# A change to a kernel

A Trainium2 kernel in raw Bass. Each change is traced through the code before it is run; then its result is given, and at the end why.

## The inputs

From the reference program:

~~~python
kernel_name = 'mk_prb_d1_jaxref_r2_d10c29'
_drawn_inputs = setup_inputs
def setup_inputs(seed: int=0):
    np.random.seed(seed)
    _w = jnp.asarray
    def _L0_attn_setup():
        import jax, jax.numpy as jnp
        import numpy as np
        B, S, D, H = (4, 1024, 512, 16)
        HD = D // H
        key = jax.random.key(seed)
        ks = jax.random.split(key, 5)
        s = 1.0 / np.sqrt(D)
        return {'x': jax.random.normal(ks[0], (B, S, D), dtype=jnp.float32), 'W_attn': jax.random.normal(ks[1], (D, 3 * D), dtype=jnp.float32) * s, 'b_attn': jnp.zeros((3 * D,), dtype=jnp.float32), 'W_proj': jax.random.normal(ks[2], (D, D), dtype=jnp.float32) * s, 'b_proj': jnp.zeros((D,), dtype=jnp.float32)}
    _L0_attn_in = _L0_attn_setup()
    def _L0_ffn_setup():
        import jax, jax.numpy as jnp
        import numpy as np
        BLOCK = 16
        _GRID = jnp.array([0.0, 0.5, 1.0, 1.5, 2.0, 3.0, 4.0, 6.0], dtype=jnp.float32)
        _MID = jnp.array([0.25, 0.75, 1.25, 1.75, 2.5, 3.5, 5.0], dtype=jnp.float32)
        def fp4_quant_dequant(x):
            shape = x.shape
            xb = x.reshape(shape[:-1] + (shape[-1] // BLOCK, BLOCK))
            scale = jnp.max(jnp.abs(xb), axis=-1, keepdims=True) / 6.0
            scale = jnp.maximum(scale, jnp.float32(1e-12))
            xn = xb / scale
            idx = jnp.searchsorted(_MID, jnp.abs(xn))
            q = _GRID[idx] * jnp.sign(xn) * scale
            return q.reshape(shape)
        def fp4_linear(x, w):
            xq = fp4_quant_dequant(x)
            wq = fp4_quant_dequant(w)
            return jnp.einsum('bsk,nk->bsn', xq, wq)
        key = jax.random.key(seed)
        k1, k2, k3, k4 = jax.random.split(key, 4)
        H, I = (512, 1408)
        x = jax.random.normal(k1, (4, 2048, H), dtype=jnp.float32)
        w_gate = jax.random.normal(k2, (I, H), dtype=jnp.float32) * 0.02
        w_up = jax.random.normal(k3, (I, H), dtype=jnp.float32) * 0.02
        w_down = jax.random.normal(k4, (H, I), dtype=jnp.float32) * 0.02
        return {'x': x, 'w_gate': w_gate, 'w_up': w_up, 'w_down': w_down}
    _L0_ffn_in = _L0_ffn_setup()
    _d = {'L0_attn_x': _L0_attn_in['x'], 'L0_attn_W_attn': _L0_attn_in['W_attn'], 'L0_attn_b_attn': _L0_attn_in['b_attn'], 'L0_attn_W_proj': _L0_attn_in['W_proj'], 'L0_attn_b_proj': _L0_attn_in['b_proj'], 'L0_ffn_w_gate': _L0_ffn_in['w_gate'], 'L0_ffn_w_up': _L0_ffn_in['w_up'], 'L0_ffn_w_down': _L0_ffn_in['w_down']}
    _x0 = _d['L0_attn_x']
    _d['L0_attn_x'] = jax.random.normal(jax.random.fold_in(jax.random.key(seed), 1), (8, 1024, 512), dtype=_x0.dtype)
    del _x0
    return _d
def setup_inputs(seed=0):
    import zlib
    import numpy as np
    out = dict(_drawn_inputs(seed))
    spreads = {'L0_attn_b_attn': (0.0, 0.1), 'L0_attn_b_proj': (0.0, 0.1)}
    factors = {}
    for name, (base, spread) in spreads.items():
        noise = np.random.default_rng([zlib.crc32(name.encode()), seed]).standard_normal(out[name].shape)
        drawn = base * np.exp(spread * noise) if base else spread * noise
        out[name] = jnp.asarray(drawn.astype(out[name].dtype))
    for name, factor in factors.items():
        out[name] = (out[name] * factor).astype(out[name].dtype)
    return out
~~~

## The kernel

This version passes the check below. Parts that the changes do not touch are left out, as marked.

~~~python
from contextlib import ExitStack
import concourse.bass as bass
from concourse import mybir
P = 128
ALU = mybir.AluOpType
ACT = mybir.ActivationFunctionType
AX = mybir.AxisListType
F32 = mybir.dt.float32
F32R = mybir.dt.float32r
BF16 = mybir.dt.bfloat16
HEADS = 16
EPS = 1e-5
MASKED = -1e30
BLK = 16
ROUND = float(2 ** 22)
TIE = 1.0 - 2.0 ** -24
MIN_SCALE = 1e-12
def attention(nc, x, w_attn, b_attn, w_proj, b_proj, qk_scratch, ones_scratch, inv_scratch, acc, norm_stats):
    B, S, D = x.shape
    HD = D // HEADS
    KC = D // P
    ST = S // P
    HG = P // HD
    G = HEADS // HG
    PAIRS = HEADS // 2
    HP = 2 * HD
    QC = 512
    NQ = S // QC
    PER = QC // P
    NQK = 2 * G * NQ
    SCALE = float(HD) ** -0.5
    KS = 3 * HD
    KM = KS + 2
    UNITS = [(c, kt, max(0, kt * P - c * QC)) for c in reversed(range(NQ)) for kt in range((c + 1) * PER)]
    NU = len(UNITS)
    ENDS = [i + 1 for i, (c, kt, _) in enumerate(UNITS) if kt == (c + 1) * PER - 1]
    ST_RING, PT_RING, SLOTS, XR = 3, 3, 4, 4
    TILES = 2 * ST
    TILE = [(h, q) for h in range(2) for t in range(ST // 2) for q in (ST - 1 - t, t)]
    SHARE = [2 if off == 0 else 1 if off < QC - P else 0 for _, _, off in UNITS]
    M_UNIT = ENDS[0] - 1
    EARLY = sum(SHARE[M_UNIT + 1:])
    INV_UNIT = 3
    assert sum(SHARE) == TILES and SHARE[M_UNIT] == 0
    def beside(p, u):
        first = TILES + EARLY + p * TILES + sum(SHARE[:u])
        return [divmod(n, TILES) for n in range(first, first + SHARE[u]) if n < PAIRS * TILES]
    AHEAD = 2 * NQ
    QK = [(g, r, c) for c in range(NQ) for g in range(AHEAD // 2) for r in range(2)]
    QK += [(g, r, c) for g in range(AHEAD // 2, G) for r in range(2) for c in range(NQ)]
    GROUP0 = max(i for i, (g, _, _) in enumerate(QK) if g == 0) + 1
    OUT = [*range(ST // 2, ST), *range(ST // 2)]
    PROJ = """QK0 QK1 QK2 T4 QK3 T5 V0 T6 V1 T7 V2 QK4 QK5 V3 QK6 V4 QK7 V5
              QK8 QK9 QK10 QK11 QK12 QK13 QK14 QK15 V6 V7""".split()
    PROJ = [(use.rstrip("0123456789"), int(use.lstrip("TQKV"))) for use in PROJ]
    DENSE = PROJ + [("N", t) for t in range(XR)] + [("P", k) for k in range(ST)]
    DN = {use: i for i, use in enumerate(DENSE)}
    ND = len(DENSE)
    assert NQ == 2 and XR == PER and AHEAD == ST - XR and len(QK) == NQK and len(PROJ) == NQK + ST + ST - XR
    assert ND % 2 == 0 and XR % 2 == 0 and (PAIRS * NU * 2) % ST_RING == 0 and (PAIRS * NU) % PT_RING == 0
    with ExitStack() as ctx:
        def sb(name, shape, dt=F32):
            return ctx.enter_context(nc.sbuf_tensor(name, shape, dt))
        def sem(name):
            return ctx.enter_context(nc.semaphore(name))
        wa = sb("wa", [P, 2, KC, 3 * D], F32R)
        wp = sb("wp", [P, KC, D])
# ... lines 68 to 70 left out
        xs = sb("xs", [P, XR, D])
        st6 = sb("st6", [P, 2, 6])
        mv = sb("mv", [P, ST, 2])
        arena = sb("arena", [P, 2, KC, S], F32R)
# ... lines 75 to 80 left out
        yt = sb("yt", [P, G, S])
        ysum = sb("ysum", [P, NQ, QC])
# ... lines 83 to 85 left out
        ob = sb("ob", [P, 2, D])
        ident = sb("ident", [P, P])
# ... lines 88 to 92 left out
        ps_dense = ctx.enter_context(nc.psum_tensor("ps_dense", [P, 2, 512], F32))
        ps_s = ctx.enter_context(nc.psum_tensor("ps_s", [P, S], F32))
        ps_st = ctx.enter_context(nc.psum_tensor("ps_st", [P, ST_RING, 512], F32))
        ps_y = ctx.enter_context(nc.psum_tensor("ps_y", [P, QC], F32))
# ... lines 97 to 102 left out
        x_in = [sem(f"a_x_in{i}") for i in range(XR)]
        bn_part = sem("a_bn_part")
        bn_tile = sem("a_bn_tile")
        var_eps = sem("a_var_eps")
        rstd = sem("a_rstd")
        normed = sem("a_normed")
        kept = sem("a_kept")
        d_full = sem("a_d_full")
        t_hi, t_lo = sem("a_t_hi"), sem("a_t_lo")
        qk_hi, qk_lo = sem("a_qk_hi"), sem("a_qk_lo")
        qk_out = [sem(f"a_qk_out{i}") for i in range(2)]
        v_done = sem("a_v_done")
# ... lines 115 to 121 left out
        st_exp = sem("a_st_exp")
        pv_done = sem("a_pv_done")
        y_copy = sem("a_y_copy")
# ... lines 125 to 128 left out
        last_inverted = sem("a_last_inverted")
        last_in = [sem(f"a_last_in{n}") for n in range(NQ)]
        y_div = sem("a_y_div")
        res_in = [sem(f"a_res_in{i}") for i in range(2)]
        o_res = sem("a_o_res")
        o_sum = sem("a_o_sum")
        o_out = [sem(f"a_o_out{i}") for i in range(2)]
        ONE = 1
        LOOPED = [*x_in, bn_part, bn_tile, var_eps, rstd, normed, kept, d_full, t_hi, t_lo, qk_hi, qk_lo, *qk_out,
                  v_done, *stack_in, s_full, s_max, m_full, m_hi, m_lo, m_in, st_full, st_exp, pv_done, y_copy, den_in, inverted,
                  last_inverted, *last_in, inv_out, inv_in, y_div, *res_in, o_res, o_sum, *o_out]
        DMA = 16
        LOADS = 7
        LOADS_AFTER = {6: 4, 7: 3, 9: 1, 11: 1, 12: 1, 13: 1, 14: 1}
        flat_pt = pt[:, :, :, :].rearrange("p r h n -> p (r h n)")
        def w_stage(k):
            return flat_pt[:, (k % 2) * 3 * D:(k % 2 + 1) * 3 * D]
        def stack(p):
            s = p % SLOTS
            return stack01[:, s] if s < 2 else arena[:, s - 2]
        def bank(kind, i):
            return ps_dense[:, DN[kind, i] % 2]
        def v_ones(t, p, h):
            first = (t * PAIRS + p) * 3 * HD + h * HP
            return v[:, first:first + HP]
        def y_rows(p, h):
            first = (p + h) % 2 * HP
            return (first, first + HD, first) if h == 0 else (first, first, first + HD)
        def over_heads():
            return stage[:, 0].rearrange("p a n -> p (a n)")
        def scores_bank(p, n):
            return ps_s[:, :] if p == 0 or n % 2 == 0 else ps_dense[:, 0]
        def y_bank(n):
            return ps_dense[:, 1] if n == 0 else ps_y[:, :]
        def filled(eng, b, kind, i, final=False):
            eng.wait_ge(d_full, b * ND + (ONE + XR + DN[kind, i] + 1 - (XR if final else 0)))
        X_BANK = [t % 2 if t < XR else DN["T", t] % 2 for t in range(ST)]
        HALVES = [(use, half) for use in PROJ for half in (0, 1)][-3 - TILES:-3]
        FIRST = {half: n for n, half in enumerate(HALVES)}
        NEEDS = {("QK", i): (c + 1) * PER for i, (_, _, c) in enumerate(QK)}
        NEEDS.update({("V", t): t + 1 for t in range(ST)})
        def batches(eng, body):
            with eng.Fori(0, B - 1) as b:
                body(b, False)
            body(B - 1, True)
        block = ctx.enter_context(nc.Block())
        @block.sync
        def _(sp):
# ... lines 177 to 180 left out
            rows = w_proj.rearrange("(k p) n -> p k n", p=P)
            sp.dma_start(wp[HD:P], rows[0:P - HD]).then_inc(b_load, DMA)
            sp.dma_start(wp[0:HD], rows[P - HD:P]).then_inc(b_load, DMA)
            sp.dma_start(bqk[:, :], b_attn[0:2 * D].rearrange("(g p) -> p g", p=P),
                         allow_slow_non_contiguous=True).then_inc(b_load, DMA)
# ... lines 186 to 192 left out
            def load_x(b, t):
                sp.wait_ge(t_hi, ONE + b * ST + max(t - XR + 1, 0))
                sp.dma_start(xs[:, t % XR], x[b, t * P:(t + 1) * P, :]).then_inc(x_in[t % XR], DMA)
# ... lines 196 to 200 left out
                def stack_loads(p):
                    g, o = p * 2 // HG, p * 2 % HG * HD
                    loads = [(stack(p)[j * HD:(j + 1) * HD, 2 * r:2 * r + 2],
                              qk_scratch[r, part, g, o:o + HP].rearrange("(h d) n -> d h n", h=2))
                             for r, parts in ((0, (0, 1, 0)), (1, (0, 0, 1))) for j, part in enumerate(parts)]
                    loads.append((stack(p)[KS:KM, 2:4], ones_scratch.unsqueeze(1).to_broadcast([2, 2, S])))
                    return [(p, *load) for load in loads]
                def load(p, dst, src):
                    sp.dma_start(dst.bitcast(F32), src).then_inc(stack_in[p % SLOTS], DMA)
                def maxima(p):
                    sp.wait_ge(m_lo, ONE + b * PAIRS + p + 1)
                    for j in range(2):
                        sp.dma_start(stack(p)[KS + j:KS + j + 1, 0:2].rearrange("o h (t n) -> o h t n", t=ST).bitcast(F32),
                                     mr[:, j].bitcast(F32)).then_inc(m_in, DMA)
# ... lines 215 to 238 left out
                def invert(p):
                    sp.wait_ge(y_copy, ONE + b * PAIRS * NQ + (p + 1) * NQ)
                    for h in range(2):
                        for n in range(NQ):
                            first = (h * S + UNITS[ENDS[n] - 1][0] * QC) // den.shape[1]
                            sp.dma_start(den[first:first + QC // den.shape[1], :],
                                         ysum[y_rows(p, h)[2]:y_rows(p, h)[2] + 1, n].rearrange("o (a k) -> o a k", k=den.shape[1]))\
                              .then_inc(den_in, DMA)
                    sp.wait_ge(inverted, ONE + b * (PAIRS - 1) + p + 1)
                    sp.dma_start(inv_scratch.rearrange("h (a k) -> (h a) k", k=den.shape[1]), inv[:, :]).then_inc(inv_out, DMA)
                    sp.wait_ge(inv_out, ONE + b * (PAIRS - 1) * DMA + (p + 1) * DMA)
                    for h in range(2):
                        sp.dma_start(over_heads()[y_rows(p, h)[1]:y_rows(p, h)[1] + HD].bitcast(F32),
                                     inv_scratch[h:h + 1, :].to_broadcast([HD, S])).then_inc(inv_in, DMA)
# ... lines 253 to 273 left out
        def _(pool):
# ... lines 275 to 289 left out
            def inv_std(b, t):
                pool.wait_ge(bn_tile, ONE + b * ST + t + 1)
                nc.gpsimd.tensor_tensor(mv[:, t, 1:2], mv[:, t, 1:2], eps[:, :], ALU.add).then_inc(var_eps, 1)
                pool.wait_ge(var_eps, ONE + b * ST + t + 1)
                nc.gpsimd.tensor_tensor(mv[:, t, 1:2], mv[:, t, 1:2], mhalf[:, :], ALU.pow).then_inc(rstd, 1)
            for t in range(XR):
                inv_std(0, t)
            def body(b, final):
                for t in range(XR, ST):
                    inv_std(b, t)
                def x_and_bias(t):
                    pool.wait_ge(res_in[t % 2], ONE + b * (ST // 2) * DMA + (t // 2 + 1) * DMA)
                    nc.gpsimd.tensor_tensor(res[:, t % 2], res[:, t % 2], bp[:, :], ALU.add).then_inc(o_res, 1)
                for t in range(2):
                    x_and_bias(t)
                pool.wait_ge(o_res, ONE + b * ST + 2)
                for p in range(PAIRS):
                    for n in range(NQ):
                        c = UNITS[ENDS[n] - 1][0]
                        cols = slice(c * QC, (c + 1) * QC)
                        if p == PAIRS - 1:
                            pool.wait_ge(last_in[n], ONE + b * 2 * DMA + 2 * DMA)
                        elif n == 0:
                            pool.wait_ge(inv_in, ONE + b * (PAIRS - 1) * 2 * DMA + (p + 1) * 2 * DMA)
                        for h in range(2):
                            rows = slice(y_rows(p, h)[1], y_rows(p, h)[1] + HD)
                            nc.gpsimd.tensor_tensor(yt[rows, p * 2 // HG, cols], ysum[rows, n],
                                                    over_heads()[rows, cols].bitcast(F32), ALU.mult).then_inc(y_div, 1)
                    if p == PAIRS - 3 and not final:
                        pool.wait_ge(y_div, ONE + b * PAIRS * NQ * 2 + (p + 1) * NQ * 2)
                        for t in range(XR):
                            inv_std(b + 1, t)
                        pool.wait_ge(rstd, ONE + (b + 1) * ST + XR)
                pool.wait_ge(y_div, ONE + b * PAIRS * NQ * 2 + PAIRS * NQ * 2)
                for t in range(2, ST):
                    x_and_bias(t)
            batches(pool, body)
        @block.vector
        def _(dve):
# ... lines 329 to 333 left out
            def stats(b, t):
                dve.wait_ge(x_in[t % XR], ONE + b * (ST // XR) * DMA + (t // XR + 1) * DMA)
                nc.vector.bn_stats(st6[:, t % 2], xs[:, t % XR]).then_inc(bn_part, 1)
                if t == 0:
                    dve.wait_ge(kept, ONE + b)
                dve.wait_ge(bn_part, ONE + b * ST + t + 1)
                nc.vector.memset(carrier[:, :], 0.0)
                nc.vector.bn_aggr(mv[:, t], st6[:, t % 2]).then_inc(bn_tile, 1)
            def norm(b, t):
                dve.wait_ge(rstd, ONE + b * ST + t + 1)
                nc.vector.tensor_scalar(xs[:, t % XR], xs[:, t % XR], mv[:, t, 0:1], mv[:, t, 1:2],
                                        ALU.subtract, ALU.mult).then_inc(normed, 1)
            def low_of_x(b, t):
                dve.wait_ge(t_hi, ONE + b * ST + t + 1)
                cols = slice(t * P, (t + 1) * P)
                nc.vector.tensor_tensor(arena[:, 1, :, cols], ps_dense[:, X_BANK[t]].rearrange("p (k n) -> p k n", k=KC),
                                        arena[:, 0, :, cols].bitcast(F32), ALU.subtract).then_inc(t_lo, 1)
            for t in range(XR):
                stats(0, t)
# ... lines 353 to 356 left out
            def body(b, final):
                def row_max(p, n):
                    h, q = TILE[n]
                    dve.wait_ge(s_full, ONE + b * PAIRS * TILES + p * TILES + n + 1)
                    nc.vector.tensor_reduce(mx[:, h * ST + q:h * ST + q + 1], scores_bank(p, n)[:, 0:(q + 1) * P], axis=AX.X,
                                            op=ALU.max, negate=True).then_inc(s_max, 1)
                def split_max(p):
                    dve.wait_ge(m_full, ONE + b * PAIRS + p + 1)
                    dve.wait_ge(m_in, ONE + b * PAIRS * 2 * DMA + p * 2 * DMA)
                    nc.vector.tensor_copy(mr[:, 0], ps_s[0:TILES, 0:P]).then_inc(m_hi, 1)
                    dve.wait_ge(m_hi, ONE + b * PAIRS + p + 1)
                    nc.vector.tensor_tensor(mr[:, 1], ps_s[0:TILES, 0:P], mr[:, 0].bitcast(F32),
                                            ALU.subtract).then_inc(m_lo, 1)
                def leave(p, n):
                    dve.wait_ge(y_div, ONE + b * PAIRS * NQ * 2 + max((p - 1) * NQ * 2 + (n + 1) * 2, 0))
                    dve.wait_ge(pv_done, ONE + b * PAIRS * NU + p * NU + ENDS[n])
                    nc.vector.tensor_copy(ysum[:, n], y_bank(n)).then_inc(y_copy, 1)
                def invert_last(n):
                    dve.wait_ge(o_out[n], ONE + b * (ST // 2) * DMA)
                    dve.wait_ge(y_copy, ONE + b * PAIRS * NQ + (PAIRS - 1) * NQ + n + 1)
                    nc.vector.reciprocal(ob[:, n], ysum[:, n]).then_inc(last_inverted, 1)
                def invert(p):
                    dve.wait_ge(den_in, ONE + b * (PAIRS - 1) * 2 * NQ * DMA + (p + 1) * 2 * NQ * DMA)
                    nc.vector.reciprocal(inv[:, :], den[:, :]).then_inc(inverted, 1)
                def add(k):
                    if k >= 2:
                        dve.wait_ge(o_out[k % 2], ONE + b * (ST // 2) * DMA + (k // 2) * DMA)
                    if k == 1:
                        dve.wait_ge(y_div, ONE + b * PAIRS * NQ * 2 + PAIRS * NQ * 2)
                    dve.wait_ge(o_res, ONE + b * ST + k + 1)
                    filled(dve, b, "P", k, final)
                    nc.vector.tensor_tensor(ob[:, k % 2], bank("P", k), res[:, k % 2], ALU.add).then_inc(o_sum, 1)
                def low_of_qk(i):
                    g, r, c = QK[i]
                    dve.wait_ge(qk_hi, ONE + b * NQK + i + 1)
                    nc.vector.scalar_tensor_tensor(out=stage[:, i % 2, 1], in0=bank("QK", i),
                                                   scalar=bqk[:, r * G + g:r * G + g + 1],
                                                   in1=stage[:, i % 2, 0].bitcast(F32), op0=ALU.add,
                                                   op1=ALU.subtract).then_inc(qk_lo, 1)
                def v_of(t):
                    filled(dve, b, "V", t)
                    dst = v[:, t * PAIRS * 3 * HD:(t + 1) * PAIRS * 3 * HD].rearrange("p (a n) -> p a n", a=PAIRS)
                    nc.vector.tensor_tensor(dst[:, :, HD:3 * HD], bank("V", t).rearrange("p (a n) -> p a n", a=PAIRS),
                                            bv[:, :].rearrange("p (a n) -> p a n", a=PAIRS), ALU.add).then_inc(v_done, 1)
                def keep():
                    dve.wait_ge(rstd, ONE + b * ST + ST)
                    nc.vector.tensor_copy(norm_stats[:, bass.ds(b * ST, ST), :], mv[:, :, :]).then_inc(kept, 1)
                aside = {("QK", 0): [(stats, b, 4)], ("QK", 1): [(norm, b, 4), (stats, b, 5)],
                         ("QK", 2): [(norm, b, 5), (stats, b, 6)], ("QK", 3): [(norm, b, 6), (stats, b, 7)],
# ... lines 406 to 419 left out
                for p in range(PAIRS):
                    for u in range(NU):
                        tiles = beside(p, u)
                        for n in tiles[:1]:
                            row_max(*n)
                        if u in ENDS:
                            leave(p, ENDS.index(u))
                            if p == PAIRS - 1:
                                invert_last(0)
                        if u == 0 and p:
                            leave(p - 1, NQ - 1)
                        for n in tiles[1:]:
                            row_max(*n)
# ... lines 433 to 436 left out
                        if p == PAIRS - 1 and not final:
                            if u < XR:
                                stats(b + 1, u)
                            if u in (5, 6):
                                for t in range(XR // 2):
                                    norm(b + 1, u % 5 * XR // 2 + t)
                leave(PAIRS - 1, NQ - 1)
                if not final:
                    for t in range(XR):
# ... lines 446 to 451 left out
        def _(act):
            for k in range(KC):
                act.wait_ge(w_load[k % 2], (k // 2 + 1) * DMA)
                nc.scalar.activation(wa[:, 0, k], w_stage(k), ACT.Copy).then_inc(w_hi, 1)
            act.wait_ge(w_lo, KC)
            act.wait_ge(b_load, 5 * DMA)
            def high_of_x(t):
                nc.scalar.activation(arena[:, 0, :, t * P:(t + 1) * P],
                                     ps_dense[:, X_BANK[t]].rearrange("p (k n) -> p k n", k=KC), ACT.Copy).then_inc(t_hi, 1)
            for t in range(XR):
                act.wait_ge(d_full, ONE + t + 1)
                high_of_x(t)
            def body(b, final):
                for kind, i in PROJ:
                    if kind == "T":
                        filled(act, b, "T", i)
                        high_of_x(i)
                    if kind != "QK":
                        continue
                    g, r, _ = QK[i]
                    act.wait_ge(qk_out[i % 2], ONE + b * (NQK // 2) * DMA + (i // 2) * DMA)
                    filled(act, b, "QK", i)
                    nc.scalar.activation(stage[:, i % 2, 0], bank("QK", i), ACT.Identity,
                                         bias=bqk[:, r * G + g:r * G + g + 1]).then_inc(qk_hi, 1)
                def load(k):
                    t = OUT[k]
                    act.wait_ge(o_sum, ONE + b * ST + max(k - 1, 0))
                    act.dma_start(res[:, k % 2], x[b, t * P:(t + 1) * P, :]).then_inc(res_in[k % 2], DMA)
                for k in range(2):
                    load(k)
                for w in range(PAIRS * NU):
                    off = UNITS[w % NU][2]
                    act.wait_ge(pv_done, ONE + b * PAIRS * NU + max(w - PT_RING + 1, 0))
                    for h in range(2):
                        act.wait_ge(st_full, ONE + b * PAIRS * NU * 2 + 2 * w + h + 1)
                        nc.scalar.activation(pt[:, w % PT_RING, h, 0:QC - off],
                                             ps_st[:, (2 * w + h) % ST_RING, 0:QC - off], ACT.Exp,
                                             scale=SCALE).then_inc(st_exp, 1)
                if not final:
                    for t in range(XR):
                        filled(act, b, "N", t)
                        high_of_x(t)
                for k, t in enumerate(OUT):
                    act.wait_ge(o_sum, ONE + b * ST + k + 1)
                    act.dma_start(acc[b, t * P:(t + 1) * P, :], ob[:, k % 2]).then_inc(o_out[k % 2], DMA)
                    if k + 2 < ST:
                        load(k + 2)
            batches(act, body)
            for i in range(2):
                act.wait_ge(o_out[i], ONE + B * (ST // 2) * DMA)
        @block.tensor
        def _(pe):
            pe.wait_ge(w_lo, KC)
            pe.wait_ge(b_load, 5 * DMA)
            pe.wait_ge(consts, 2)
            def transpose_x(b, t):
                pe.wait_ge(normed, ONE + b * ST + t + 1)
                for k in range(KC):
                    last = nc.tensor.transpose(ps_dense[:, X_BANK[t], k * P:(k + 1) * P],
                                               xs[:, t % XR, k * P:(k + 1) * P], ident[:, :])
                last.then_inc(d_full, 1)
            for t in range(XR):
                if t >= 2:
                    pe.wait_ge(t_lo, ONE + t - 1)
                transpose_x(0, t)
            def body(b, final):
                def emptied(kind, i):
                    n = DN[kind, i] - 2
                    if n < 0:
                        pe.wait_ge(o_sum, ONE + b * ST)
                        return
                    k, j = DENSE[n - (XR if final and kind == "P" and i < 2 else 0)]
                    if k == "N":
                        pe.wait_ge(t_lo, ONE + (b + 1) * ST + j + 1)
                        return
                    s, per = {"T": (t_lo, ST), "QK": (qk_lo, NQK), "V": (v_done, ST), "P": (o_sum, ST)}[k]
                    pe.wait_ge(s, ONE + b * per + j + 1)
                def split_product(use, left, right):
                    terms = [(k, lh, rh) for k in range(KC) for lh, rh in ((0, 0), (0, 1), (1, 0))]
                    for n, (k, lh, rh) in enumerate(terms):
                        if n == len(terms) // 2 and (use, 0) in FIRST:
                            scores(0, FIRST[use, 0])
                        last = nc.tensor.matmul(bank(*use), left(lh, k), right(rh, k), start=n == 0, stop=n == len(terms) - 1)
                    last.then_inc(d_full, 1)
                    if (use, 1) in FIRST:
                        scores(0, FIRST[use, 1])
# ... lines 538 to 554 left out
                def maxima(p):
                    pe.wait_ge(s_max, ONE + b * PAIRS * TILES + (p + 1) * TILES)
                    nc.tensor.transpose(ps_s[:, 0:P], mx[:, :], ident[:, :]).then_inc(m_full, 1)
# ... lines 558 to 570 left out
                def times_v(p, u):
                    c, kt, off = UNITS[u]
                    n = 0 if u < ENDS[0] else 1
                    if kt == 0:
                        pe.wait_ge(y_copy, ONE + b * PAIRS * NQ + max(p * NQ + n - 1, 0))
                    w = p * NU + u
                    pe.wait_ge(st_exp, ONE + b * PAIRS * NU * 2 + 2 * w + 2)
                    for h in range(2):
                        row = y_rows(p, h)[0]
                        last = nc.tensor.matmul(y_bank(n)[row:row + HP, off:QC], v_ones(kt, p, h),
                                                pt[:, w % PT_RING, h, 0:QC - off], start=kt == 0,
                                                stop=kt == (c + 1) * PER - 1)
                    last.then_inc(pv_done, 1)
                split = 0
                for use in PROJ:
                    kind, i = use
                    if kind == "T":
                        emptied(*use)
                        transpose_x(b, i)
                        continue
                    emptied(*use)
                    if NEEDS[use] > split:
                        split = NEEDS[use]
                        pe.wait_ge(t_lo, ONE + b * ST + split)
                    if kind == "QK":
                        g, r, c = QK[i]
# ... lines 597 to 601 left out
                    if use == PROJ[-2]:
                        maxima(0)
                pe.wait_ge(v_done, ONE + b * ST + ST)
                for n in range(EARLY):
                    scores(1, n)
# ... lines 607 to 619 left out
                        maxima(p + 1)
                times_v(PAIRS - 1, NU - 1)
                if not final:
                    for t in range(XR):
                        emptied("N", t)
                        if t == 1:
                            pe.wait_ge(y_copy, ONE + b * PAIRS * NQ + (PAIRS - 1) * NQ + 1)
                        transpose_x(b + 1, t)
                for k, t in enumerate(OUT):
                    emptied("P", k)
                    if k % PER == 0:
                        pe.wait_ge(y_div, ONE + b * PAIRS * NQ * 2 + (PAIRS - 1) * NQ * 2 + (k // PER + 1) * 2)
                    for g in range(G):
                        last = nc.tensor.matmul(bank("P", k), yt[:, g, t * P:(t + 1) * P], wp[:, g, :],
                                                start=g == 0, stop=g == G - 1)
                    last.then_inc(d_full, 1)
            batches(pe, body)
def feed_forward(nc, x, w_gate, w_up, w_down, acc, norm_stats, out):
    N, D = x.shape
    F = w_gate.shape[0]
    KC, FC = D // P, F // P
    NT = N // P
    CH = [(f, min(512, F - f)) for f in range(0, F, 512)]
    DR = D // P
    TR = [(f, min(8, FC - f)) for f in range(0, FC, 8)]
    assert len(CH) == 3 and len(TR) == 2
    X_AT = FC * 3 * 2 // 3
    DMA = 16
    ONE = 1
    with ExitStack() as ctx:
        def sb(name, shape, dt=F32):
            return ctx.enter_context(nc.sbuf_tensor(name, shape, dt))
        def sem(name):
            return ctx.enter_context(nc.semaphore(name))
# ... lines 654 to 670 left out
        ident = sb("f_ident", [P, P])
        ps = ctx.enter_context(nc.psum_tensor("f_ps", [P, 3, 2, 512], F32))
        ps_o = ctx.enter_context(nc.psum_tensor("f_ps_o", [P, D], F32))
# ... lines 674 to 680 left out
        x_in, a_in, o_out = sem("f_x_in"), sem("f_a_in"), sem("f_o_out")
# ... lines 682 to 692 left out
        def blocks(a):
            return a.rearrange("p (n k) -> p n k", k=BLK)
        def wide(a):
            return a.unsqueeze(2).to_broadcast([P, a.shape[1], BLK])
        LINKS = 5
        def quantise(chain, base, src, t, d, a, sc, scaled, absed, abs_value, done):
            step = [0]
            def link(ins):
                step[0] += 1
                ins.then_inc(chain, 1)
                nc.vector.wait_ge(chain, base + step[0])
# ... lines 704 to 716 left out
        def parts(cols):
            return [(f, min(4, cols // P - f)) for f in range(0, cols // P, 4)]
        GU_PARTS, D_PARTS = len(parts(D)), len(parts(F))
# ... lines 720 to 730 left out
            def load_x(t):
                sp.dma_start(xt[:, :], x[bass.ds(t * P, P), :]).then_inc(x_in, DMA)
            def load_acc(t):
                sp.dma_start(at[:, :], acc[bass.ds(t * P, P), :]).then_inc(a_in, DMA)
            def store(t):
                sp.wait_ge(o_add, t + 1)
                sp.dma_start(out[bass.ds(t * P, P), :], ot[:, :]).then_inc(o_out, DMA)
# ... lines 738 to 753 left out
        def _(pool):
            pool.memset(ident[:, :], 0.0).then_inc(zeroed, 1)
            pool.wait_ge(zeroed, 1)
            pool.affine_select(out=ident[:, :], in_=ident[:, :], compare_op=ALU.not_equal, fill=1.0,
                               base=0, pattern=[[-1, P]], channel_multiplier=1).then_inc(consts, 1)
        def out_of(w_gu, j, f, n):
            if w_gu < 2:
                return lambda part: wgu[:, part, w_gu, f:f + n, bass.ds(j * P, P)]
            return lambda part: wd[:, part, f:f + n, bass.ds(j * P, P)]
        def weight_tiles(eng, one):
            with eng.Fori(0, FC) as j:
                for gu in range(2):
                    one(gu, j, j * 2 * GU_PARTS + gu * GU_PARTS, parts(D), j * 2 + gu)
            with eng.Fori(0, DR) as j:
                one(2, j, j * D_PARTS + 2 * FC * GU_PARTS, parts(F), j + 2 * FC)
        @block.vector
        def _(dve):
            def one(w, j, first, some, tile):
                cols = D if w < 2 else F
                dve.wait_ge(w_in, tile * DMA + DMA)
                quantise(w_chain, tile * LINKS, h[:, 0:cols], ht[:, 0:cols], hd[:, 0:cols], ha[:, 0:cols],
                         hs[:, :, 0:cols // BLK], w_t, w_abs, tile + 1, (w_d, tile + 1, w_q))
                for n, (f, k) in enumerate(some):
                    dst = out_of(w, j, f, k)
                    dve.wait_ge(w_hi, first + n + 1)
                    nc.vector.tensor_tensor(dst(1), ps[:, n, 0, 0:k * P].rearrange("p (k n) -> p k n", k=k),
                                            dst(0).bitcast(F32), ALU.subtract).then_inc(w_lo, 1)
            weight_tiles(dve, one)
            def quantise_x(t):
                dve.wait_ge(x_in, t * DMA + DMA)
                if not isinstance(t, int) or t:
                    dve.wait_ge(xt_lo, t)
                nc.vector.tensor_scalar(xd[:, :], xt[:, :], norm_stats[:, bass.ds(t, 1), 0], norm_stats[:, bass.ds(t, 1), 1],
                                        ALU.subtract, ALU.mult).then_inc(x_n, 1)
                dve.wait_ge(x_n, t + 1)
                quantise(x_chain, t * LINKS, xd[:, :], xq[:, :], xd[:, :], xa[:, :], xsc, x_t, x_abs, t + 1,
                         (x_d, t + 1, x_q))
            def quantise_h(t):
                dve.wait_ge(h_mul, t * 3 + 3)
                quantise(h_chain, t * LINKS, h[:, :], ht[:, :], hd[:, :], ha[:, :], hs, h_t, h_abs, t + 1,
                         (h_d, t + 1, h_q))
            def times_up(t, c):
                f, n = CH[c]
                dve.wait_ge(s_done, t * 3 + c + 1)
                nc.vector.tensor_tensor(h[:, f:f + n], silu[:, c, 0:n], ps[:, [0, 1, 1][c], 1, 0:n],
                                        ALU.mult).then_inc(h_mul, 1)
            def low_of_h(t, n):
                f, k = TR[n]
                dve.wait_ge(ht_hi, t * 2 + n + 1)
                slot = ps[:, [2, 0][n]].rearrange("p a b -> p (a b)")[:, 0:k * P].rearrange("p (k n) -> p k n", k=k)
                nc.vector.tensor_tensor(hqt[:, 1, f:f + k], slot, hqt[:, 0, f:f + k].bitcast(F32),
                                        ALU.subtract).then_inc(ht_lo, 1)
            def low_of_x(t):
                dve.wait_ge(xt_hi, t + 1)
                nc.vector.tensor_tensor(xqt[:, 1], ps[:, 2, 0].rearrange("p (k n) -> p k n", k=KC),
                                        xqt[:, 0].bitcast(F32), ALU.subtract).then_inc(xt_lo, 1)
            def add(t):
                dve.wait_ge(a_in, t * DMA + DMA)
                dve.wait_ge(o_full, t + 1)
                if not isinstance(t, int) or t:
                    dve.wait_ge(o_out, t * DMA)
                nc.vector.tensor_tensor(ot[:, :], ps_o[:, :], at[:, :], ALU.add).then_inc(o_add, 1)
# ... lines 816 to 844 left out
            def one(w, j, first, some, tile):
                cols = D if w < 2 else F
                act.wait_ge(w_t, ONE + tile + 1)
                nc.scalar.activation(ha[:, 0:cols], ht[:, 0:cols], ACT.Abs, scale=ROUND).then_inc(w_abs, 1)
                for n, (f, k) in enumerate(some):
                    act.wait_ge(w_full, first + n + 1)
                    nc.scalar.activation(out_of(w, j, f, k)(0), ps[:, n, 0, 0:k * P].rearrange("p (k n) -> p k n", k=k),
                                         ACT.Copy).then_inc(w_hi, 1)
            weight_tiles(act, one)
            def abs_x(t):
                act.wait_ge(x_t, t + 1)
                nc.scalar.activation(xa[:, :], xq[:, :], ACT.Abs, scale=ROUND).then_inc(x_abs, 1)
            def abs_h(t):
                act.wait_ge(h_t, t + 1)
                nc.scalar.activation(ha[:, :], ht[:, :], ACT.Abs, scale=ROUND).then_inc(h_abs, 1)
            def silu_of(t, c):
                f, n = CH[c]
                act.wait_ge(gu_full, t * 3 + c + 1)
                nc.scalar.activation(silu[:, c, 0:n], ps[:, [0, 1, 1][c], 0, 0:n], ACT.Silu).then_inc(s_done, 1)
            def high_of_h(t, n):
                f, k = TR[n]
                act.wait_ge(ht_full, t * 2 + n + 1)
                slot = ps[:, [2, 0][n]].rearrange("p a b -> p (a b)")[:, 0:k * P].rearrange("p (k n) -> p k n", k=k)
                nc.scalar.activation(hqt[:, 0, f:f + k], slot, ACT.Copy).then_inc(ht_hi, 1)
            def high_of_x(t):
                act.wait_ge(xt_full, t + 1)
                nc.scalar.activation(xqt[:, 0], ps[:, 2, 0].rearrange("p (k n) -> p k n", k=KC), ACT.Copy).then_inc(xt_hi, 1)
# ... lines 872 to 896 left out
            def one(w, j, first, some, tile):
                pe.wait_ge(w_q, tile + 1)
                pe.wait_ge(w_lo, ONE + first)
                for n, (f, k) in enumerate(some):
                    for i in range(k):
                        last = nc.tensor.transpose(ps[:, n, 0, i * P:(i + 1) * P], ht[:, (f + i) * P:(f + i + 1) * P],
                                                   ident[:, :])
                    last.then_inc(w_full, 1)
            weight_tiles(pe, one)
            def transpose_x(t):
                pe.wait_ge(x_q, t + 1)
                for k in range(KC):
                    last = nc.tensor.transpose(ps[:, 2, 0, k * P:(k + 1) * P], xq[:, k * P:(k + 1) * P], ident[:, :])
                last.then_inc(xt_full, 1)
            def transpose_h(t, n):
                f, k = TR[n]
                for i in range(k):
                    last = nc.tensor.transpose(ps[:, [2, 0][n], i // 4, i % 4 * P:(i % 4 + 1) * P],
                                               ht[:, (f + i) * P:(f + i + 1) * P], ident[:, :])
                last.then_inc(ht_full, 1)
            def gate_up(t, c):
                f, n = CH[c]
                for gu in range(2):
                    terms = [(k, a, b) for k in range(KC) for a, b in ((0, 0), (0, 1), (1, 0))]
                    for i, (k, a, b) in enumerate(terms):
                        last = nc.tensor.matmul(ps[:, [0, 1, 1][c], gu, 0:n], xqt[:, a, k], wgu[:, b, gu, k, f:f + n],
                                                start=i == 0, stop=i == len(terms) - 1)
                last.then_inc(gu_full, 1)
            def down(t, next_x=False):
                terms = [(k, a, b) for k in range(FC) for a, b in ((0, 0), (0, 1), (1, 0))]
                for i, (k, a, b) in enumerate(terms):
                    if next_x and i == X_AT:
                        transpose_x(t + 2)
                    last = nc.tensor.matmul(ps_o[:, :], hqt[:, a, k], wd[:, b, k], start=i == 0, stop=i == len(terms) - 1)
                last.then_inc(o_full, 1)
# ... lines 932 to 966 left out
def layer(nc, x, w_attn, b_attn, w_proj, b_proj, w_gate, w_up, w_down, out):
    B, S, D = x.shape
    groups = D // P
    with ExitStack() as ctx:
        qk_scratch = nc.dram_tensor("qk_scratch", (2, 2, groups, P, S), F32).ap()
        ones_scratch = nc.dram_tensor("ones_scratch", (2, S), F32).ap()
        inv_scratch = nc.dram_tensor("inv_scratch", (2, S), F32).ap()
        acc = nc.dram_tensor("acc_scratch", (B, S, D), F32).ap()
        norm_stats = ctx.enter_context(nc.sbuf_tensor("norm_stats", [P, B * S // P, 2], F32))
        attention(nc, x, w_attn, b_attn, w_proj, b_proj, qk_scratch, ones_scratch, inv_scratch, acc, norm_stats)
        flat = "b s d -> (b s) d"
        feed_forward(nc, x.rearrange(flat), w_gate, w_up, w_down, acc.rearrange(flat), norm_stats, out.rearrange(flat))
_INS = ["L0_attn_x", "L0_attn_W_attn", "L0_attn_b_attn", "L0_attn_W_proj", "L0_attn_b_proj",
        "L0_ffn_w_gate", "L0_ffn_w_up", "L0_ffn_w_down"]
def kernel(**inputs):
# ... lines 982 to 987 left out
    for name in _INS:
        a = _np.ascontiguousarray(inputs[name])
        arrays[f"in_{name}"] = a
        args.append(nc.dram_tensor(f"in_{name}", a.shape, _mybir.dt.from_np(a.dtype), kind="ExternalInput").ap())
    shape = tuple(inputs["L0_attn_x"].shape)
    args.append(nc.dram_tensor("out_0", shape, _mybir.dt.float32, kind="ExternalOutput").ap())
# ... lines 994 to 997 left out
~~~

## The check

Each version is built for the chip and then run in the instruction-level simulator with its race detector on. The run must end, and the outputs must be finite and agree with the reference within bounds. A version can fail by a data race, a semaphore race, a deadlock, NaN or inf, wrong values, a read of memory that it has not written, or a refusal by the build. The simulator fills memory that was never written with NaN and refuses most reads of bytes that still belong to an earlier tile.

## Change 1, to the kernel above

~~~diff
--- before.py
+++ after.py
@@ -373,8 +373,13 @@
                     nc.vector.tensor_copy(ysum[:, n], y_bank(n)).then_inc(y_copy, 1)
                 def invert_last(n):
                     dve.wait_ge(o_out[n], ONE + b * (ST // 2) * DMA)
-                    dve.wait_ge(y_copy, ONE + b * PAIRS * NQ + (PAIRS - 1) * NQ + n + 1)
-                    nc.vector.reciprocal(ob[:, n], ysum[:, n]).then_inc(last_inverted, 1)
+                    if n == 0:
+                        dve.wait_ge(pv_done, ONE + b * PAIRS * NU + (PAIRS - 1) * NU + ENDS[n])
+                        src = y_bank(n)
+                    else:
+                        dve.wait_ge(y_copy, ONE + b * PAIRS * NQ + (PAIRS - 1) * NQ + n + 1)
+                        src = ysum[:, n]
+                    nc.vector.reciprocal(ob[:, n], src).then_inc(last_inverted, 1)
                 def invert(p):
                     dve.wait_ge(den_in, ONE + b * (PAIRS - 1) * 2 * NQ * DMA + (p + 1) * 2 * NQ * DMA)
                     nc.vector.reciprocal(inv[:, :], den[:, :]).then_inc(inverted, 1)
@@ -423,9 +428,9 @@
                         for n in tiles[:1]:
                             row_max(*n)
                         if u in ENDS:
-                            leave(p, ENDS.index(u))
                             if p == PAIRS - 1:
                                 invert_last(0)
+                            leave(p, ENDS.index(u))
                         if u == 0 and p:
                             leave(p - 1, NQ - 1)
                         for n in tiles[1:]:
@@ -437,9 +442,9 @@
                         if p == PAIRS - 1 and not final:
                             if u < XR:
                                 stats(b + 1, u)
-                            if u in (5, 6):
-                                for t in range(XR // 2):
-                                    norm(b + 1, u % 5 * XR // 2 + t)
+                            if u == 6:
+                                for t in range(XR):
+                                    norm(b + 1, t)
                 leave(PAIRS - 1, NQ - 1)
                 if not final:
                     for t in range(XR):
@@ -625,14 +630,26 @@
                         if t == 1:
                             pe.wait_ge(y_copy, ONE + b * PAIRS * NQ + (PAIRS - 1) * NQ + 1)
                         transpose_x(b + 1, t)
-                for k, t in enumerate(OUT):
+                def output(k, groups):
+                    t = OUT[k]
+                    for g in groups:
+                        last = nc.tensor.matmul(bank("P", k), yt[:, g, t * P:(t + 1) * P], wp[:, g, :],
+                                                start=g == 0, stop=g == G - 1)
+                    if g == G - 1:
+                        last.then_inc(d_full, 1)
+                pe.wait_ge(y_div, ONE + b * PAIRS * NQ * 2 + (G - 1) * (HG // 2) * NQ * 2)
+                pe.wait_ge(y_copy, ONE + b * PAIRS * NQ + (PAIRS - 1) * NQ + 1)
+                for k in range(2):
                     emptied("P", k)
+                    output(k, range(G - 1))
+                for k in range(ST):
                     if k % PER == 0:
                         pe.wait_ge(y_div, ONE + b * PAIRS * NQ * 2 + (PAIRS - 1) * NQ * 2 + (k // PER + 1) * 2)
-                    for g in range(G):
-                        last = nc.tensor.matmul(bank("P", k), yt[:, g, t * P:(t + 1) * P], wp[:, g, :],
-                                                start=g == 0, stop=g == G - 1)
-                    last.then_inc(d_full, 1)
+                    if k < 2:
+                        output(k, [G - 1])
+                    else:
+                        emptied("P", k)
+                        output(k, range(G))
             batches(pe, body)
 def feed_forward(nc, x, w_gate, w_up, w_down, acc, norm_stats, out):
     N, D = x.shape
~~~

### Trace

1. Hunks in order.
 - `invert_last(0)` now waits on `pv_done` instead of `y_copy`, and reads PSUM `y_bank(0)` instead of `ysum[:, 0]`. It still writes `ob[:, 0]` and increments `last_inverted`.
 - At `u in ENDS`, `invert_last(0)` moves ahead of `leave(p, 0)`.
 - The four `norm(b + 1, t)` calls move from units 5 and 6 to unit 6 only (`xs`, `normed`).
 - On the tensor engine, products P0 and P1 are split. Groups 0 to 2 are issued early behind new waits on `y_div` and `y_copy`; group 3 and `d_full` follow the old `y_div` wait. Banks 0 and 1 of `ps_dense`, plus `yt` and `wp`.

2. Constants: S=1024, QC=512, PER=4, ST=8, HD=32, HG=4, G=4, PAIRS=8. UNITS holds c=1 with kt 0..7, then c=0 with kt 0..3, so NU=12 and ENDS=[8, 12]. DENSE has 28 PROJ entries, 4 N and 8 P, so ND=40. N0..N3 are 28..31 and P0 is 32. P0 and N2 are in bank 0; P1, N3 and `y_bank(0)` are in bank 1.

3. Is the new operand of `reciprocal` legal and written? VectorE may read PSUM, and this is the single tensor input, fp32. At kt=0 `off` is 0, so each head's matmul writes 64 rows over all 512 columns, and the two heads cover 128 rows. The wait is ONE + b*96 + 84 + 8, the same value `leave(7, 0)` uses, and it is met by the matmul of unit 7, whose `stop` is true. The accumulator is complete.

4. Can the tensor engine overwrite bank 1 during that read? Units 8..11 of pair 7 write `ps_y`. N0 uses bank 0, and N1 waits `y_copy` at b*16 + 15 + ONE. That increment comes from `leave(7, 0)`, now issued behind the reciprocal on VectorE, whose queue the Trainium skill's PSUM page calls strict FIFO. The copy's increment therefore follows the reciprocal's reads. In the final batch the new `y_copy` wait before P1 does the same job.

5. Is `ob[:, 0]` free? `o_out[0]` at ONE + b*64 is still waited, which covers all of the earlier batches' stores. Later `add(0)` overwrites it after `filled(dve, b, "P", 0, final)`. The `d_full` increment of P0 comes with group 3, behind `y_div` at b*32 + 28 + 2, and the Pool multiplies counted there waited for `last_in[0]`. The ordering survives.

6. Formerly `last_inverted` followed `leave(7, 0)`, which waits `y_div` at 26 (pair 6, n=0). Does the earlier inversion let a load hit `over_heads()` while pair 6 reads it? `y_rows` for pair 6 gives multiply rows 32..63 and 64..95; for pair 7 it gives 96..127 and 0..31. The rows are disjoint. Pair 5 shares rows with pair 7, but `leave(6, 1)` at u=0 of pair 7 waits y_div 24, so pair 5 is finished.

7. What else did the old chain carry? Pool for p=7, n=0 runs `pool.wait_ge(last_in[n], ONE + b * 2 * DMA + 2 * DMA)` and then `tensor_tensor(yt[rows, ...], ysum[rows, n], over_heads()[rows, cols]...)`. It reads `ysum[:, 0]`, which `leave(7, 0)` writes by `tensor_copy(ysum[:, n], y_bank(n)).then_inc(y_copy, 1)`. No `y_copy` wait is printed in the Pool loop.
 - Before: tensor_copy, `y_copy` 15, reciprocal, `last_inverted`, the load, `last_in[0]`, Pool. The read was ordered after the copy.
 - After: reciprocal, `last_inverted`, the load, `last_in[0]`, Pool. The copy is issued after the reciprocal and signals only `y_copy`. FIFO order places it later than the `last_inverted` increment, so that increment says nothing about it.

8. Does another path order the read of step 7? For b=0, `leave(7, 0)` waits `y_div` at 1 + 26, which orders the copy after Pool's pair 6, n=0 reads: the other direction. Pool then does pair 6, n=1, with no new wait, and reaches the `last_in[0]` wait. Its earlier `inv_in` for pair 6 rests on `y_copy` 14, one short of 15. The waits inside the `p == PAIRS - 3` branch concern pair 5 and statistics. The first two `res_in` waits and the `o_res` wait precede the pair loop. Nothing printed on Pool reaches `y_copy` 15 for n=0.

9. The issue of the `last_in` loads by the sync queue lies in lines left out, so a `y_copy` wait there cannot be excluded. The diff does not touch it. The old chain through `last_inverted` made such a wait unnecessary, and the printed `invert(p)` likewise leans on transitive order for `over_heads()`. In time the copy would usually beat a DMA's roughly 2 µs, so values may come out right; that is not an ordering.

10. `norm` at unit 6: the calls stay in order t=0..3, and each waits `rstd`. Pool produces those at p=5 from `stats(b + 1, u)` at u=0..3 of pair 7, without needing `leave(7, 0)`. All four still precede u=8, and the transposes wait on `normed`. Neither a cycle nor a missing wait arises.

11. Early groups: `y_div` at b*32 + 3*2*2*2 = b*32 + 24 covers pairs 0..5, exactly `yt` groups 0..2 for tiles 4 and 5. `emptied("P", 0)` and `("P", 1)` are kept: `t_lo` of N2 and N3, or `v_done` 7 and 8 in the final batch. In that batch, bank 0 also held odd score tiles. For p=6 `beside` starts at 116 and ends before 128, and is empty for p=7, so all `row_max` reads precede `leave(7, 0)` on VectorE and the `y_copy` wait covers them.

12. Accumulation: P0 opens in bank 0 and P1 in bank 1, with `start` at g=0 only. Group 3 adds with `stop`, so neither `first_mm` clears the other's bank. `if g == G - 1` leaves out `d_full` for range(3) and gives one increment per product, in the order P0, P1, so `filled` counts hold. For k=4 the `y_div` 32 wait remains. The wait on `y_copy` 15 needs `y_div` 26 and unit 7 only, so no deadlock follows.

13. Weighing: the split output product, the PSUM read and the later norms hold. The Pool read of `ysum[:, 0]` for pair 7 has lost its order against the VectorE copy on every printed path, in every batch. The expected first failure is a data race on `ysum`; the remaining doubt is a wait in the unseen sync lines.

Verdict before the run: it fails with a data race (chance of passing: 17 in 100).

### Result

The version failed with a data race.

~~~text
RaceCondition: Single-core race (core 0)
READ(ysum) without proper synchronization with prior op WRITE(ysum) which is DVE instruction #252, but this READ is only synchronized with DVE instructions through #251.
Prior Instruction I-1999 : DVE TensorCopy wait:S[a_pv_done]>=R[DVE_tmp_1991] out=[dt.float32@ysum_set:[[1024, 128], [1, 512]]] in=[dt.float32@ps_dense_set+512:[[1024, 128], [1, 512]]]  update:S[a_y_copy]++1
Current Instruction I-902 :  PL TensorTensor wait:S[a_last_in0]>=R[Pool_tmp_899] out=[dt.float32@yt_set+396800:[[4096, 32], [1, 512]]] in=[dt.float32@ysum_set+98304:[[1024, 32], [1, 512]], dt.float32@stage_set+197120:[[2048, 32], [1, 512]]] op=AluOpType.mult  update:S[a_y_div]++1
~~~

## Trying a fix

Step 7 found this fault: Pool instruction I-902, released by `a_last_in0`, reads `ysum[:, 0]`, while the `tensor_copy` I-1999 is DVE instruction #252 and the read is synchronized only through #251. The Pool loop itself has to wait for that copy's `y_copy` increment.

~~~diff
--- before.py
+++ after.py
@@ -310,4 +310,5 @@
                         if p == PAIRS - 1:
                             pool.wait_ge(last_in[n], ONE + b * 2 * DMA + 2 * DMA)
+                            pool.wait_ge(y_copy, ONE + b * PAIRS * NQ + (PAIRS - 1) * NQ + n + 1)
                         elif n == 0:
                             pool.wait_ge(inv_in, ONE + b * (PAIRS - 1) * 2 * DMA + (p + 1) * 2 * DMA)
~~~

For pair 7, n=0 the wait is ONE + b*16 + 15, exactly the increment of `leave(7, 0)`, so the read follows the copy. That copy needs only `y_div` at 26 and unit 7, both independent of the new wait, so no cycle arises. For n=1 the count 16 repeats an order already carried by `invert_last(1)`. The remaining doubt is a second lost order in the unprinted sync lines or in the early output products. Chance of passing: 86 in 100.

The patched version passed the check.

The pass confirms that `y_copy` 15 orders Pool's read, with every hunk in place; no hunk was tested alone, and the patched version was not run on a chip. It cures the fault and gives up nothing of the change. Two wordings need correction. Pool "has to wait": a `y_copy` wait before the sync queue's load would also do. The copy "needs only": it also queues behind `invert_last(0)`, which waits `o_out[0]`. Neither closes a cycle.

## Why change 1 failed

Before the change, `invert_last(0)` followed the copy and waited `y_copy`, so the chain through `last_inverted` and the load carried the copy to Pool.

The deciding rule is from the Trainium skill's PSUM page: an engine-attached increment marks completion of its own instruction, hence not of a later one. A chip has the same hazard. The DMA gives no sure margin, since the copy also waits `y_div` 26; if that is late, only Pool's pair 6, n=1 multiplies stand between. Wrong values on a chip: not run.

The trace in hindsight. Steps 7 and 8 decided it, and both hold. Step 9 left open a `y_copy` wait in the left-out sync lines; the first run settles that none ordered this read. Its "usually beat" estimate is not run. The first message names neither the PSUM read, the split P0 and P1 products nor the later norms. The patched version keeps all of them and passes, which agrees with steps 3 to 6 and 10 to 12 as far as the check sees, though it tests none of them alone. One sentence of step 12 is too narrow: the wait on `y_copy` 15 does not need "`y_div` 26 and unit 7 only", because `leave(7, 0)` now queues behind `invert_last(0)`, which also waits `o_out[0]` at ONE + b*64. Those are stores of earlier batches, so its conclusion that no deadlock follows holds.

To carry over. When a change moves a producer's signal ahead of another write on the same engine, list every consumer that relied on that signal for the other write too, and check that each is still ordered after that write's completion, by its own increment or by another signal that follows it.
